# A change to a kernel

A Trainium2 kernel in raw Bass. Each change is traced through the code before it is run; then its result is given, and at the end why.

## The inputs

From the reference program:

~~~python
kernel_name = 'mk_macaron_d1_jaxref_r8_043eac'
_drawn_inputs = setup_inputs
def setup_inputs(seed: int=0):
    np.random.seed(seed)
    _w = jnp.asarray
    def _L0_attn_setup():
        import jax, jax.numpy as jnp
        import numpy as np
        from jax import lax
        N_EMBD = 128
        N_HEAD = 16
        HEAD_DIM = N_EMBD // N_HEAD
        EPS = 1e-06
        B, T = (4, 256)
        def _feature_map(x):
            return jax.nn.elu(x) + 1.0
        key = jax.random.key(seed)
        ks = jax.random.split(key, 5)
        scale = 1.0 / np.sqrt(N_EMBD)
        return {'x': jax.random.normal(ks[0], (B, T, N_EMBD), jnp.float32), 'W_attn': jax.random.normal(ks[1], (N_EMBD, 3 * N_EMBD), jnp.float32) * scale, 'b_attn': jax.random.normal(ks[2], (3 * N_EMBD,), jnp.float32) * 0.01, 'W_proj': jax.random.normal(ks[3], (N_EMBD, N_EMBD), jnp.float32) * scale, 'b_proj': jax.random.normal(ks[4], (N_EMBD,), jnp.float32) * 0.01}
    _L0_attn_in = _L0_attn_setup()
    def _L0_ffn_setup():
        import jax, jax.numpy as jnp
        import numpy as np
        B, S = (4, 64)
        H = 128
        I = 352
        E = 8
        K = 2
        IS = 176
        key = jax.random.key(seed)
        ks = jax.random.split(key, 8)
        def init(k, shape, fan_in):
            return (jax.random.normal(k, shape, jnp.float32) / np.sqrt(fan_in)).astype(jnp.float32)
        return {'hidden_states': jax.random.normal(ks[0], (B, S, H), jnp.float32), 'gate_w': init(ks[1], (H, E), H), 'Wg': init(ks[2], (E, H, I), H), 'Wu': init(ks[3], (E, H, I), H), 'Wd': init(ks[4], (E, I, H), I), 'Sg': init(ks[5], (H, IS), H), 'Su': init(ks[6], (H, IS), H), 'Sd': init(ks[7], (IS, H), IS)}
    _L0_ffn_in = _L0_ffn_setup()
    _d = {'L0_attn_x': _L0_attn_in['x'], 'L0_attn_W_attn': _L0_attn_in['W_attn'], 'L0_attn_b_attn': _L0_attn_in['b_attn'], 'L0_attn_W_proj': _L0_attn_in['W_proj'], 'L0_attn_b_proj': _L0_attn_in['b_proj'], 'L0_ffn_gate_w': _L0_ffn_in['gate_w'], 'L0_ffn_Wg': _L0_ffn_in['Wg'], 'L0_ffn_Wu': _L0_ffn_in['Wu'], 'L0_ffn_Wd': _L0_ffn_in['Wd'], 'L0_ffn_Sg': _L0_ffn_in['Sg'], 'L0_ffn_Su': _L0_ffn_in['Su'], 'L0_ffn_Sd': _L0_ffn_in['Sd']}
    _x0 = _d['L0_attn_x']
    _d['L0_attn_x'] = jax.random.normal(jax.random.fold_in(jax.random.key(seed), 1), (32, 256, 128), dtype=_x0.dtype)
    del _x0
    return _d
def setup_inputs(seed=0):
    import zlib
    import numpy as np
    out = dict(_drawn_inputs(seed))
    spreads = {}
    factors = {'L0_attn_b_attn': 3.526, 'L0_attn_b_proj': 3.795}
    for name, (base, spread) in spreads.items():
        noise = np.random.default_rng([zlib.crc32(name.encode()), seed]).standard_normal(out[name].shape)
        drawn = base * np.exp(spread * noise) if base else spread * noise
        out[name] = jnp.asarray(drawn.astype(out[name].dtype))
    for name, factor in factors.items():
        out[name] = (out[name] * factor).astype(out[name].dtype)
    return out
~~~

## The kernel

This version passes the check below. Parts that the changes do not touch are left out, as marked.

~~~python
import math
from contextlib import ExitStack
import concourse.bass as bass
from concourse import mybir
F32, F16, I32, U32 = mybir.dt.float32, mybir.dt.float16, mybir.dt.int32, mybir.dt.uint32
ALU = mybir.AluOpType
ACT = mybir.ActivationFunctionType
AX = mybir.AxisListType
P = 128
D = 128
E = 8
K = 2
# ... lines 13 to 15 left out
T = B * S
TILE = P
NJ = 4
GT = NJ * TILE
NG = T // GT
HEADS, HD = 16, 8
BLK = 256
HALVES = BLK // P
NBLK = T * K // BLK + E
# ... lines 25 to 33 left out
SX, SWT, SH, SY, SBIAS = 10, 8, 2, 4, 10
# ... lines 35 to 39 left out
VD = HD + 1
KVW = HEADS * HD * VD
PHASES = 5
LAST = 4
MERGED = 12
COMPLETE = 10
XE = 4
ROWS_AHEAD = 4
def macaron(nc, x, w_attn, b_attn, w_proj, b_proj, gate_w, wg, wu, wd, sg, su, sd, out):
    ctx = ExitStack()
    with ctx:
        def sb(name, shape, dt=F32):
            return ctx.enter_context(nc.sbuf_tensor(name, shape, dt))
        def ps(name, shape, dt=F32):
            return ctx.enter_context(nc.psum_tensor(name, shape, dt))
        def sem(name):
            return ctx.enter_context(nc.semaphore(name))
# ... lines 57 to 59 left out
        PR = sb("PR", [P, NG * NJ * K])
# ... lines 61 to 69 left out
        WSIZE = E * NC * D
        space = sb("space", [P, 3 * WSIZE])
        expert_w = [space[:, w * WSIZE:(w + 1) * WSIZE] for w in range(3)]
        taken = [0]
        def reused(pattern, **sizes):
            n, at = 1, taken[0]
            for size in sizes.values():
                n *= size
            taken[0] += n
            return space[:, at:at + n].rearrange(pattern, **sizes)
# ... lines 80 to 90 left out
        before = sb("before", [P, P], F16)
# ... lines 92 to 130 left out
        past = sb("past", [P, NBLK], F16)
        eb = sb("eb", [P, NBLK])
        rowf = sb("rowf", [P, NBLK])
        block_row = sb("block_row", [P, NBLK])
        row_i = sb("row_i", [P, NBLK], I32)
        exp_i = sb("exp_i", [P, NBLK + 2], I32)
        xe = [sb(f"xe{v}", [P, HALVES, WORDS]) for v in range(XE)]
        eT = [sb(f"eT{u}", [P, 2, BLK], F16) for u in range(2)]
        esil = [sb(f"esil{u}", [P, NC * BLK]) for u in range(2)]
        eh32 = [sb(f"eh32{u}", [P, NC * BLK]) for u in range(2)]
        ehT = [sb(f"ehT{u}", [P, 2, NC, BLK], F16) for u in range(2)]
        ey = [sb(f"ey{u}", [P, HALVES, D]) for u in range(2)]
        places = sb("places", [P, NBLK * HALVES])
# ... lines 144 to 158 stand in the diff
        is_row = sb("is_row", [P, 2])
        ffn = [0]
        PSUM = ps("PSUM", [P, 8 * 512])
        def bank(n, m=1):
# ... lines 163 to 180 left out
        s_small_weights, s_first_tokens, s_tokens = sem("s_small_weights"), sem("s_first_tokens"), sem("s_tokens")
        s_filled, s_constants, s_weights_low, s_weights_high = sem("s_filled"), sem("s_constants"), sem("s_weights_low"), sem("s_weights_high")
        s_expert_weights, s_bias_zeroed = [sem(f"s_expert_weights{w}") for w in range(3)], sem("s_bias_zeroed")
        s_phase = sem("s_phase")
        s_gates_high, s_gates_low = sem("s_gates_high"), sem("s_gates_low")
        s_norm_high, s_norm_low, s_norm_turned, s_xT = sem("s_norm_high"), sem("s_norm_low"), sem("s_norm_turned"), sem("s_xT")
        s_logits, s_chosen, s_positions, s_placed_rows = sem("s_logits"), sem("s_chosen"), sem("s_positions"), sem("s_placed_rows")
        s_margin, s_tanh = sem("s_margin"), sem("s_tanh")
        s_shared_gates, s_shared_ups, s_shared_silu, s_shared_hidden, s_shared_high, s_shared_low, s_shared_out, s_shared_added = (
            sem("s_shared_gates"), sem("s_shared_ups"), sem("s_shared_silu"), sem("s_shared_hidden"), sem("s_shared_high"), sem("s_shared_low"), sem("s_shared_out"), sem("s_shared_added"))
        s_scattered = [sem(f"s_scattered{v}") for v in range(ROWS_AHEAD)]
        s_row_words, s_second_tokens = sem("s_row_words"), sem("s_second_tokens")
        s_row_ends, s_padded, s_tables = sem("s_row_ends"), sem("s_padded"), sem("s_tables")
        s_fresh, s_fresh_turned, s_fresh_T, s_fresh_sums = sem("s_fresh"), sem("s_fresh_turned"), sem("s_fresh_T"), sem("s_fresh_sums")
        s_offsets, s_offsets_turned, s_offsets_T, s_block_sums = (
            sem("s_offsets"), sem("s_offsets_turned"), sem("s_offsets_T"), sem("s_block_sums"))
        s_block_rows = [sem(f"s_block_rows{v}") for v in range(XE)]
        s_block_turned, s_block_T, s_block_products, s_block_silu, s_block_hidden, s_block_high, s_block_low, s_block_out, s_block_results, s_block_places = (
            sem("s_block_turned"), sem("s_block_T"), sem("s_block_products"), sem("s_block_silu"), sem("s_block_hidden"), sem("s_block_high"), sem("s_block_low"),
            sem("s_block_out"), sem("s_block_results"), sem("s_block_places"))
# ... lines 201 to 209 stand in the diff
        s_y, s_y_high, s_y_turned, s_yaT, s_projected, s_attention_added = (
            sem("s_y"), sem("s_y_high"), sem("s_y_turned"), sem("s_yaT"), sem("s_projected"), sem("s_attention_added"))
        s_stored = sem("s_stored")
        def wait(eng, s, v):
            if not isinstance(v, int) or v > 0:
                eng.wait_ge(s, v)
        def phase_end(eng, n):
            eng.drain().then_inc(s_phase, 1)
            eng.wait_ge(s_phase, PHASES * n)
        def pairs(eng, first, last, step, tail=2, head=2):
            for n in range(first, first + head):
                step(n, n % 2)
            with eng.Fori(0, (last - first - head - tail) // 2) as i:
                step(i * 2 + (first + head), 0)
                step(i * 2 + (first + head + 1), 1)
            for n in range(last - tail, last):
                step(n, n % 2)
        def fours(eng, first, last, step):
            for n in range(first, first + XE):
                step(n, n % XE)
            with eng.Fori(0, (last - first - 2 * XE) // XE) as i:
                for v in range(XE):
                    step(i * XE + (first + XE + v), v)
            for n in range(last - XE, last):
                step(n, n % XE)
# ... lines 235 to 265 left out
        def cols(n, width, at=0, size=None):
            return bass.ds(n * width + at, width if size is None else size)
        def X3(n):
            return X[:, cols(n, GT)].rearrange("p (j d) -> p j d", j=NJ)
        block = ctx.enter_context(nc.Block())
        @block.sync
        def _(sp):
            def tokens(ap, g):
                return ap[g * GT:(g + 1) * GT, :].rearrange("(j p) d -> p j d", p=P)
            sp.dma_start(X3(0), tokens(x, 0)).then_inc(s_first_tokens, 16)
            sp.dma_start(X3(1), tokens(x, 1)).then_inc(s_first_tokens, 16)
# ... lines 277 to 287 left out
            for g in range(2, 4):
                sp.dma_start(X3(g), tokens(x, g)).then_inc(s_second_tokens, 16)
            for g in range(4, NG):
                sp.dma_start(X3(g), tokens(x, g)).then_inc(s_tokens, 16)
# ... lines 292 to 299 left out
            def pads(f):
                wait(sp, s_row_ends, f + 1)
# ... lines 302 to 308 left out
            def load_block(f):
                def step(n, v):
                    if isinstance(n, int) and n == (f + 1) * NBLK - 1:
                        sp.wait_ge(s_block_rows[v], (n - v) * (16 // XE))
                        sp.drain().then_inc(s_block_rows[v], 16)
                        return
                    m = n - f * NBLK
                    wait(sp, s_block_T, n - (XE - 1))
                    wait(sp, s_block_places, n - (XE - 1))
                    if isinstance(m, int) and m < XE:
                        at = first_rows[m]
                    else:
                        at = sp.value_load(row_i[0:1, bass.ds(m, 1)], min_val=0, max_val=ROWS - BLK)
                    sp.dma_start(xe[v][:, :, :], routed[bass.ds(at, BLK), :].rearrange("(p h) w -> p h w", p=P)
                                 ).then_inc(s_block_rows[v], 16)
# ... lines 324 to 334 stand in the diff
                             pad_rows[:, :, :]).then_inc(s_padded, 16)
            for f in range(2):
                pads(f)
                sp.wait_ge(s_tables, f + 1)
                first_rows = [sp.value_load(row_i[0:1, m:m + 1], min_val=0, max_val=ROWS - BLK) for m in range(XE)]
# ... lines 340 to 390 stand in the diff
        @block.gpsimd
        def _(pool):
            pool.memset(bias_f[:, :], 0.0)
# ... lines 394 to 404 left out
            pool.memset(exp_i[:, NBLK:NBLK + 2], 0)
# ... lines 406 to 436 left out
            def scatter(n, u):
                pool.wait_ge(s_placed_rows, n + 1)
                pool.wait_ge(s_row_words, n + 1)
                pool.tensor_tensor(ticket[:, u:u + 1], ones32[:, 0:1], ones32[:, 0:1], ALU.mult).then_inc(s_ticket, 1)
# ... lines 441 to 444 left out
            def results(n, u):
                if isinstance(n, int) and n in (NBLK - 1, 2 * NBLK - 1):
                    pool.drain().then_inc(s_carrier, 1)
                    return
                pool.wait_ge(s_block_results, n + 1)
                pool.tensor_tensor(carrier[:, u:u + 1], ones32[:, 0:1], ones32[:, 0:1], ALU.mult).then_inc(s_carrier, 1)
                for h in range(HALVES):
                    pool.indirect_dma_start(result, bass.IndirectOffsetOnAxis(ap=eidx[u][:, h:h + 1], axis=0),
                                            ey[u][:, h, :], None, bounds_check=K * T - 1, oob_is_err=False
                                            ).then_inc(s_results[u], 16)
            def low(n, dst, slot, high, s_high, s_low):
                pool.wait_ge(s_high, n + 1)
                pool.tensor_tensor(dst, xn[:, slot, :, :], high, ALU.subtract).then_inc(s_low, 1)
            def outer(m, q, a):
                pool.wait_ge(s_features, m * 2 + (q + 1))
                k4 = qk[:, q, a, D:2 * D].rearrange("p (h j i) -> p h j i", h=HEADS, j=1).to_broadcast([P, HEADS, VD, HD])
# ... lines 461 to 472 stand in the diff
                ffn[0] = f
                if f == 0:
                    fours(pool, 0, NG, scatter)
                else:
                    def step(m, u, route, attend, ready, settle):
# ... lines 478 to 489 stand in the diff
                            outer(m + 2, 0, 0)
                            outer(m + 2, 0, 1)
                        if settle:
# ... lines 493 to 498 stand in the diff
                phase_end(pool, 2 * f + 1)
# ... lines 500 to 505 stand in the diff
            def part(dst, src):
                return act.activation(dst, src, ACT.Copy, scale=float(2 ** SWT))
            def expert_weights(w, b):
                if not isinstance(w, int):
# ... lines 510 to 513 left out
                for dst, src in weight_parts(w, b):
                    last = part(dst[0], src)
                last.then_inc(s_weights_high, 1)
            def normalize(dst, slot, g):
                xs = X3(g)
                for j in range(NJ):
                    act.activation(dst[:, j, :], xs[:, j, :], ACT.Identity, scale=rstd[:, slot, j:j + 1],
                                   bias=shift[:, slot, j:j + 1])
                act.drain()
            def norm_first(g, v, known):
                act.wait_ge(s_deviations, known)
                wait(act, s_norm_low, g)
                normalize(PXN, v, g)
            def high_first(g, v):
                wait(act, s_scattered[v], (g - v) * (16 * K * NJ // ROWS_AHEAD))
                act.activation(row[v][:, :, 0:D // 2].bitcast(F16), PXN, ACT.Copy).then_inc(s_norm_high, 1)
            def norm(n, u, g):
                act.wait_ge(s_deviations, g + (NG + 3))
                normalize(xn[:, 0, :, :], 0, g)
            def high(n, u, g):
                act.wait_ge(s_scattered[u], (g - u) * (16 * K * NJ // 2) + 16 * K * NJ * NG // ROWS_AHEAD)
                act.activation(row[u][:, :, 0:D // 2].bitcast(F16), xn[:, 0, :, :], ACT.Copy).then_inc(s_norm_high, 1)
            def evacuate(n, u):
                act.wait_ge(s_norm_turned, n + 1)
                act.activation(xT[u][:, :, :], PT[:, :].rearrange("p (a t) -> p a t", a=2), ACT.Copy).then_inc(s_xT, 1)
            def shared_silu(n, c):
                act.wait_ge(s_shared_gates, n * UNITS + (c + 1))
                act.activation(ssil[:, c, :], PS[ffn[0]][c][0][0:SW, :], ACT.Silu,
                               scale=2.0 ** -(SX + SWT)).then_inc(s_shared_silu, 1)
            def shared_high(n):
                act.wait_ge(s_shared_hidden, n * UNITS + UNITS)
                wait(act, s_shared_out, n)
                act.activation(shT[:, 0, :, :], HIDDEN[ffn[0]], ACT.Copy).then_inc(s_shared_high, 1)
            def tanh(n):
                act.wait_ge(s_margin, n + 1)
                act.activation(th[:, :], margin[:, :], ACT.Tanh, scale=0.5 * 2.0 ** -(SX + SWT)).then_inc(s_tanh, 1)
            def words(n, v, g, added=None):
# ... lines 551 to 556 left out
                if not isinstance(n, int) or n >= ROWS_AHEAD:
                    act.activation(row[v][:, :, WORDS - 2], row[v][:, :, WORDS - 2], ACT.Copy,
                                   bias=float((2 if ffn[0] else ROWS_AHEAD) * K * GT))
                act.drain()
                pr = PR[:, cols(g, NJ * K)].rearrange("p (j k) -> p j k", k=K)
                for k in range(K):
                    last = act.activation(pr[:, :, k], th[:, :], ACT.Copy, scale=0.5 - k, bias=0.5)
                last.then_inc(s_row_words, 1)
            def norm_high(m):
                act.wait_ge(s_deviations, m + (NG + 1))
                normalize(xn[:, 1, :, :], 1, m)
                act.activation(xa[:, 0, :, :], xn[:, 1, :, :], ACT.Copy).then_inc(s_attn_high, 1)
            def norm_evacuate(m):
                act.wait_ge(s_attn_turned, m + 1)
                act.activation(xaT[:, :, :], PT[:, :].rearrange("p (a t) -> p a t", a=2), ACT.Copy).then_inc(s_xaT, 1)
            def features(m, q):
                act.wait_ge(s_qkv_products, m * NJ + (2 * q + 2))
                act.activation(expo[:, q, :, :], PQKV[:, :, 0:2 * D], ACT.Exp, scale=2.0 ** -SF, bias=exp_shift[:, :])
                for a in range(2):
# ... lines 576 to 588 stand in the diff
                act.wait_ge(s_y_turned, m + 1)
                act.activation(yaT[:, 0, :], PT32[:, :], ACT.Copy, scale=float(2 ** SY)).then_inc(s_y_high, 1)
            def silu(n, u):
                act.wait_ge(s_block_products, n + 1)
                act.activation(esil[u][:, :], PSUM[:, 1536 * u:1536 * u + 768], ACT.Silu,
                               scale=2.0 ** -(SX + SWT)).then_inc(s_block_silu, 1)
            def hi(n, u):
                act.wait_ge(s_block_hidden, n + 1)
                act.activation(ehT[u][:, 0, :, :], eh32[u][:, :].rearrange("p (c t) -> p c t", c=NC), ACT.Copy
                               ).then_inc(s_block_high, 1)
            def results(n, u):
                act.wait_ge(s_block_out, n + 1)
                wait(act, s_results[u], res_value(n, u))
                wait(act, s_carrier, n - 1)
                act.activation(eidx[u][:, :], places[:, cols(n - ffn[0] * NBLK, HALVES)], ACT.Copy)
                act.activation(ey[u][:, :, :], PE_Y[:, 0:BLK].rearrange("p (h d) -> p h d", h=HALVES), ACT.Copy,
                               scale=0.5 * 2.0 ** -(SH + SWT)).then_inc(s_block_results, 1)
            def res_value(n, u):
                return (n - u) * (16 * HALVES // 2) - 16 * HALVES * u * ffn[0]
            def experts(f):
                n0, n1 = f * NBLK, (f + 1) * NBLK
                def step(n, u):
                    silu(n, u)
                    hi(n - 1, 1 - u)
                    results(n - 2, u)
# ... lines 614 to 627 left out
                act.drain().then_inc(s_block_results, 1)
            def attention_weights():
# ... lines 630 to 633 left out
                act.activation(bias[:, :], bias_f[:, :], ACT.Copy, scale=2.0 ** SBIAS).then_inc(s_weights_high, 1)
# ... lines 635 to 661 left out
            def streams(m, u, route, attend, ready, settle):
                n = m + NG
                if settle:
                    words(n - 1, 1 - u, m - 1, m if route else None)
# ... lines 666 to 676 stand in the diff
                if route:
                    norm(n, u, m)
                    high(n, u, m)
                if ready:
# ... lines 681 to 683 left out
                if ready:
                    features(m + 2, 0)
                if route:
                    evacuate(n, u)
                if ready:
# ... lines 689 to 691 left out
            ffn[0] = 0
# ... lines 693 to 695 left out
            for w, n in ((GW, E), (SGW, FS), (SUW, FS)):
                last = part(w[:, 0, :], small_w[:, o:o + n])
                o += n
            last.then_inc(s_gates_high, 1)
            norm_first(0, 0, known(0))
            high_first(0, 0)
            evacuate(0, 0)
            part(SDW[0:SW, 0, :], small_w[0:SW, o + 4 * D:o + 4 * D + SC * D]).then_inc(s_weights_high, 1)
# ... lines 704 to 709 stand in the diff
            phase_end(act, 3)
            experts(1)
            phase_end(act, 4)
        @block.tensor
        def _(pe):
# ... lines 715 to 718 left out
            def transpose_group(src, s):
                for part in range(2):
                    for j in range(NJ):
                        mm = pe.transpose(PT[:, part * GT + j * P:part * GT + (j + 1) * P], src(part, j), ident[:, :])
                mm.then_inc(s, 1)
            def transposes(n, u, m=None, ready=False):
                pe.wait_ge(s_norm_low, n + 1)
                if m is None:
                    wait(pe, s_xT, n)
# ... lines 728 to 732 left out
            def logits(n, u, read=0):
                pe.wait_ge(s_xT, n + 1)
                if ffn[0] == 0:
                    wait(pe, s_placed_rows, n)
# ... lines 737 to 754 left out
            def gates(n, u):
                wait(pe, s_shared_silu, n * UNITS)
# ... lines 757 to 760 left out
            def ups(n, u):
                wait(pe, s_shared_low, n)
# ... lines 763 to 766 left out
            def positions(n, read=0):
                pe.wait_ge(s_chosen, n + 1)
                wait(pe, s_sums_read, read)
# ... lines 770 to 790 left out
            def down(n, m=None):
                pe.wait_ge(s_shared_low, n + 1)
                if m is None:
                    wait(pe, s_shared_added, n)
# ... lines 795 to 803 left out
            def attention_transposes(m):
                pe.wait_ge(s_attn_low, m + 1)
                if not isinstance(m, int) or m > 1:
                    pe.wait_ge(s_yaT, m - 1)
                else:
                    wait(pe, s_xaT, m)
                transpose_group(lambda part, j: xa[:, part, j, :], s_attn_turned)
            def qkv_products(m, q, a):
                j = 2 * q + a
                if q == 0:
# ... lines 814 to 816 left out
                    else:
                        wait(pe, s_qkv_parts, m * 2)
                        wait(pe, s_features, m * 2)
# ... lines 820 to 826 left out
            def running_sums(m, q, a):
                j = 2 * q + a
                pe.wait_ge(s_outer, m * NJ + (j + 1))
                wait(pe, s_sums_read, m * NJ + j)
# ... lines 831 to 844 left out
            def project(m):
                if not isinstance(m, int) or m > 1:
                    pe.wait_ge(s_shared_added, m + (NG - 1))
                else:
                    wait(pe, s_attention_added, m)
# ... lines 850 to 858 left out
            def block_transposes(n, v):
                pe.wait_ge(s_block_rows[v], (n - v) * (16 // XE) + 16)
                wait(pe, s_block_T, n)
# ... lines 862 to 872 left out
            def block_gate_up(n, u, e, ahead=None, v=0):
                pe.wait_ge(s_block_T, n + 1)
                wait(pe, s_block_hidden, n - 1)
# ... lines 876 to 883 left out
            def block_down(n, u, e):
                pe.wait_ge(s_block_low, n + 1)
                wait(pe, s_block_results, n)
# ... lines 887 to 893 left out
            def experts(f):
                n0, n1 = f * NBLK, (f + 1) * NBLK
                PASS = 2 * XE
                def step(m, v, e, turn=True, down=True, read=True):
                    n, u, w = m + n0, v % 2, (v + 1) % XE
                    if turn:
                        block_transposes(n + 1, w)
                    block_gate_up(n, u, e[v], m + 1 if read else None, w)
                    if read:
                        e[w] = number(w)
                    if down:
                        block_down(n - 2, u, e[v - 2])
# ... lines 906 to 946 left out
            def streams(m, u, route, attend, ready, settle):
                n = m + NG
                if settle:
                    last = isinstance(m, int) and m >= NG - 1
# ... lines 951 to 1007 left out
        def _(dve):
            def low(dst, src, high, scale):
                return dve.scalar_tensor_tensor(out=dst, in0=src, scalar=float(2 ** scale), in1=high,
                                                op0=ALU.mult, op1=ALU.subtract)
# ... lines 1012 to 1021 left out
            def moments(slot, g):
                xs = X3(g)
                for j in range(NJ):
                    dve.bn_stats(stats[:, slot, j, :], xs[:, j, :])
                dve.drain()
                for j in range(NJ):
                    dve.bn_aggr(mv[:, slot, j, :], stats[:, slot, j, :])
            def deviations(count, first=0, last=2):
                q = slice(first, last)
                v, y, a, h = var[:, q, :], rstd[:, q, :], newton[:, q, :], shift[:, q, :]
                dve.drain()
                dve.tensor_scalar(v, mv[:, q, :, 1], EPS_LN, KAPPA * 2.0 ** (-2 * SX), ALU.add, ALU.mult)
                dve.drain()
                dve.tensor_scalar(y.bitcast(I32), v.bitcast(I32), -0.5, float(0x5f3759df), ALU.mult, ALU.add)
                dve.drain()
                dve.tensor_tensor(a, y, y, ALU.mult)
                dve.drain()
                dve.tensor_tensor(a, a, v, ALU.mult)
                dve.drain()
                dve.scalar_tensor_tensor(out=h, in0=a, scalar=R1, in1=a, op0=ALU.add, op1=ALU.mult)
                dve.drain()
                dve.scalar_tensor_tensor(out=y, in0=h, scalar=R2, in1=y, op0=ALU.add, op1=ALU.mult)
                dve.drain()
                dve.tensor_tensor(a, y, y, ALU.mult)
                dve.drain()
                dve.scalar_tensor_tensor(out=a, in0=a, scalar=-0.5 / KAPPA, in1=v, op0=ALU.mult, op1=ALU.mult)
                dve.drain()
                dve.scalar_tensor_tensor(out=y, in0=a, scalar=1.5, in1=y, op0=ALU.add, op1=ALU.mult)
                dve.drain()
                dve.scalar_tensor_tensor(out=shift[:, q, :], in0=mv[:, q, :, 0], scalar=-1.0, in1=y, op0=ALU.mult,
                                         op1=ALU.mult).then_inc(s_deviations, count)
            def choose(n, u, g):
                wait(dve, s_row_words, n)
# ... lines 1055 to 1069 left out
                dve.tensor_tensor(chosen[:, :, :], pick[:, 0, :, :], pick[:, 1, :, :], ALU.add).then_inc(s_chosen, 1)
            def place(n, u, g):
# ... lines 1072 to 1081 left out
                wait(dve, s_ticket, n - 1)
                dve.tensor_reduce(idx[u][:, :, :], pk[:, :, :, :], AX.X, ALU.max).then_inc(s_placed_rows, 1)
            def shared(n, c):
                dve.wait_ge(s_shared_silu, n * UNITS + (c + 1))
                dve.wait_ge(s_shared_ups, n * UNITS + (c + 1))
                dve.scalar_tensor_tensor(out=HIDDEN[ffn[0]][:, c, :], in0=PS[ffn[0]][c][1][0:SW, :], scalar=2.0 ** (SH - SX - SWT),
                                         in1=ssil[:, c, :], op0=ALU.mult, op1=ALU.mult).then_inc(s_shared_hidden, 1)
            def shared_low(n):
                dve.wait_ge(s_shared_high, n + 1)
                low(shT[:, 1, :, :], HIDDEN[ffn[0]], shT[:, 0, :, :], 0).then_inc(s_shared_low, 1)
            def shared_add(n, g):
                dve.wait_ge(s_shared_out, n + 1)
                xg = X[:, cols(g, GT)]
                dve.scalar_tensor_tensor(out=xg, in0=POS[ffn[0]], scalar=0.5 * 2.0 ** -(SH + SWT), in1=xg,
                                         op0=ALU.mult, op1=ALU.add).then_inc(s_shared_added, 1)
# ... lines 1097 to 1128 left out
            def block_mult(n, u):
                dve.wait_ge(s_block_silu, n + 1)
                at = 1536 * u + NC * BLK
                dve.scalar_tensor_tensor(out=eh32[u][:, :], in0=PSUM[:, at:at + NC * BLK], scalar=2.0 ** (SH - SX - SWT),
                                         in1=esil[u][:, :], op0=ALU.mult, op1=ALU.mult).then_inc(s_block_hidden, 1)
            def block_in(n, v, m):
                dve.wait_ge(s_block_turned, n + 1)
                dve.tensor_copy(eT[v % 2][:, :, :], PE_T[:, 0:2 * BLK].rearrange("p (a t) -> p a t", a=2)).then_inc(s_block_T, 1)
                dve.scalar_tensor_tensor(out=places[:, cols(m, HALVES)], in0=xe[v][:, :, WORDS - 1], scalar=eb[:, bass.ds(m, 1)],
                                         in1=xe[v][:, :, WORDS - 2], op0=ALU.not_equal, op1=ALU.add).then_inc(s_block_places, 1)
            def block_low(n, u):
                dve.wait_ge(s_block_high, n + 1)
                low(ehT[u][:, 1, :, :], eh32[u][:, :].rearrange("p (c t) -> p c t", c=NC), ehT[u][:, 0, :, :], 0
                    ).then_inc(s_block_low, 1)
            def experts(f):
                n0, n1 = f * NBLK, (f + 1) * NBLK
                def step(n, v, ahead=True, merge=None):
                    u = v % 2
                    if ahead:
                        block_in(n + 1, (v + 1) % XE, n + 1 - n0)
                    if merge is not None:
                        combine_last(*merge, 0)
                    block_low(n - 1, 1 - u)
                    block_mult(n, u)
                    if merge is not None:
                        dve.drain()
                        combine_last(*merge, 1)
                block_in(n0, 0, 0)
                block_in(n0 + 1, 1, 1)
                block_mult(n0, 0)
# ... lines 1159 to 1199 stand in the diff
                                         op0=ALU.min, op1=ALU.max).then_inc(s_features, 1)
            def attend(m, q, a):
                j = 2 * q + a
                dve.wait_ge(s_running_sums, m * NJ + (j + 1))
                q4 = qk[:, q, a, 0:D].rearrange("p (h j i) -> p h j i", h=HEADS, j=1).to_broadcast([P, HEADS, VD, HD])
                dve.tensor_tensor(prod[:, a, :].rearrange("p (h j i) -> p h j i", h=HEADS, j=VD),
                                  PKV[:, :].rearrange("p (h j i) -> p h j i", h=HEADS, j=VD), q4, ALU.mult).then_inc(s_sums_read, 1)
                dve.drain()
                dve.tensor_reduce(num[:, j, :, :], prod[:, a, :].rearrange("p (h j i) -> p h j i", h=HEADS, j=VD),
                                  AX.X, ALU.add)
            def divide(m):
                dve.drain()
                dve.tensor_scalar(rden[:, :, :], num[:, :, :, HD], EPS_DEN * 4.0 ** SF, None, ALU.add)
# ... lines 1213 to 1215 left out
                dve.tensor_tensor(y32[:, :, :].rearrange("p j (h i) -> p j h i", h=HEADS), num[:, :, :, 0:HD],
                                  rden[:, :, :].rearrange("p j (h i) -> p j h i", i=1).to_broadcast([P, NJ, HEADS, HD]),
                                  ALU.mult).then_inc(s_y, 1)
            def y_low(m):
                dve.wait_ge(s_y_high, m + 1)
                low(yaT[:, 1, :], PT32[:, :], yaT[:, 0, :], SY).then_inc(s_yaT, 1)
# ... lines 1222 to 1226 left out
            def down_weights():
                dve.wait_ge(s_weights_high, 1)
                o = E + 2 * FS + 4 * D
                low(SDW[0:SW, 1, :], small_w[0:SW, o:o + SC * D], SDW[0:SW, 0, :], SWT).then_inc(s_weights_low, 1)
# ... lines 1231 to 1289 left out
            deviations(1, 0, 1)
            moments(1, 1)
            dve.wait_ge(s_gates_high, 1)
            o = 0
            for w, n in ((GW, E), (SGW, FS), (SUW, FS)):
                last = low(w[:, 1, :], small_w[:, o:o + n], w[:, 0, :], SWT)
                o += n
            last.then_inc(s_gates_low, 1)
# ... lines 1298 to 1301 left out
            moments(2, 2)
            moments(3, 3)
            choose(0, 0, 0)
            groups(dve, first_ffn)
# ... lines 1306 to 1311 stand in the diff
                end = isinstance(m, int) and m == NG
# ... lines 1313 to 1322 stand in the diff
                    attend(m + 1, 0, 1)
                if settle:
                    shared(n - 1, 1)
# ... lines 1326 to 1333 left out
                        ends()
                        tables(1)
                    shared_low(n - 1)
# ... lines 1337 to 1344 stand in the diff
                    features(m + 2, 1)
                if attending:
                    divide(m + 1)
                if settle:
                    shared_add(n - 1, m - 1)
                if route:
                    choose(n, u, m)
                if attending:
                    y_low(m + 1)
                if ready:
                    attend(m + 2, 0, 0)
# ... lines 1356 to 1372 stand in the diff
    import numpy as _np
    import concourse.bacc as _bacc
    from concourse import mybir as _mybir
# ... lines 1376 to 1387 left out
    return r.results[0]["out_0_dram"].reshape(B, S, D)
~~~

## The check

Each version is built for the chip and then run in the instruction-level simulator with its race detector on. The run must end, and the outputs must be finite and agree with the reference within bounds. A version can fail by a data race, a semaphore race, a deadlock, NaN or inf, wrong values, a read of memory that it has not written, or a refusal by the build. The simulator fills memory that was never written with NaN and refuses most reads of bytes that still belong to an earlier tile.

## Change 1, to the kernel above

~~~diff
--- before.py
+++ after.py
@@ -144,15 +144,14 @@
         eidx = [sb(f"eidx{u}", [P, HALVES], U32) for u in range(2)]
         carrier = sb("carrier", [P, 2])
         ticket = sb("ticket", [P, ROWS_AHEAD])
-        Y = [reused("p (j k d) -> p j k d", j=NJ, k=K, d=D) for u in range(2)]
-        YL = [space[:, u * K * GT:(u + 1) * K * GT].rearrange("p (j k d) -> p j k d", j=NJ, k=K) for u in range(LAST)]
+        YL = [reused("p (j k d) -> p j k d", j=NJ, k=K, d=D) for u in range(LAST)]
         xa = sb("xa", [P, 2, NJ, D], F16)
         xaT = sb("xaT", [P, 2, GT], F16)
         expo = sb("expo", [P, 2, 2, 2 * D])
         qk = sb("qk", [P, 2, 2, 2 * D])
         val = sb("val", [P, 2, 2, HEADS, VD])
         kv = reused("p (q a w) -> p q a w", q=2, a=2, w=KVW)
-        num = reused("p (j h v) -> p j h v", j=NJ, h=HEADS, v=VD)
+        num = sb("num", [P, NJ, HEADS, VD])
         rden = sb("rden", [P, NJ, HEADS])
         y32 = reused("p (j d) -> p j d", j=NJ, d=D)
         yaT = sb("yaT", [P, 2, GT], F16)
@@ -201,9 +200,8 @@
         s_carrier = sem("s_carrier")
         s_ticket = sem("s_ticket")
         s_results = [sem("s_results0"), sem("s_results1")]
-        s_Y = [sem("s_Y0"), sem("s_Y1")]
         s_YL = [sem(f"s_YL{u}") for u in range(LAST)]
-        s_combined, s_weighed, s_deviations = sem("s_combined"), sem("s_weighed"), sem("s_deviations")
+        s_combined, s_deviations = sem("s_combined"), sem("s_deviations")
         s_attn_high, s_attn_low, s_attn_turned, s_xaT = sem("s_attn_high"), sem("s_attn_low"), sem("s_attn_turned"), sem("s_xaT")
         s_qkv_products, s_qkv_parts, s_features, s_outer, s_running_sums, s_sums_read = (
             sem("s_qkv_products"), sem("s_qkv_parts"), sem("s_features"), sem("s_outer"), sem("s_running_sums"), sem("s_sums_read"))
@@ -324,11 +322,48 @@
                 return step
             def results(g):
                 return result[bass.ds(g * (GT * K), GT * K), :].rearrange("(p j k) d -> p j k d", p=P, k=K)
-            def load_results(g, u):
-                wait(sp, s_combined, g - 1)
-                sp.dma_start(Y[u], results(g)).then_inc(s_Y[u], 16)
             def load_last(g, u):
                 sp.dma_start(YL[u], results(g)).then_inc(s_YL[u], 16)
+            def store(g):
+                sp.wait_ge(s_combined, g + (NG + 1))
+                sp.dma_start(out[bass.ds(g * GT, GT), :].rearrange("(j p) d -> p j d", p=P), X3(g)).then_inc(s_stored, 16)
+            def landed(f, g):
+                if not isinstance(g, int):
+                    sp.wait_ge(s_block_results, g * NJ + (f * NBLK + COMPLETE + 3))
+                    return
+                for u in range(2):
+                    sp.wait_ge(s_results[u], 16 * HALVES * (f * (NBLK // 2 - u) + COMPLETE // 2 + 1 - u + g * (NJ // 2)))
+            def merged(f, g, u):
+                landed(f, g)
+                load_last(g, u)
+                if f and (not isinstance(g, int) or g >= 2):
+                    store(g - 2)
+            def expert_loads(f):
+                block_of = load_block(f)
+                for n in range(XE):
+                    block_of(f * NBLK + n, n)
+                with sp.Fori(0, LAST - 1) as i:
+                    for v in range(XE):
+                        block_of(i * XE + (f * NBLK + XE + v), v)
+                for g in range(LAST):
+                    for v in range(XE):
+                        block_of(f * NBLK + LAST * XE + g * XE + v, v)
+                        if v == 2:
+                            merged(f, g, g)
+                with sp.Fori(0, MERGED // LAST - 1) as i:
+                    for u in range(LAST):
+                        for v in range(XE):
+                            block_of(i * (LAST * XE) + (f * NBLK + 2 * LAST * XE + u * XE + v), v)
+                            if v == 2:
+                                merged(f, i * LAST + (LAST + u), u)
+                for g in range(MERGED, MERGED + 2):
+                    for v in range(XE):
+                        block_of(f * NBLK + LAST * XE + g * XE + v, v)
+                        if v == 2:
+                            merged(f, g, g % LAST)
+                sp.drain().then_inc(s_phase, 1)
+                for g in range(MERGED + 2, NG):
+                    merged(f, g, g % LAST)
             sp.wait_ge(s_filled, 1)
             for e in range(E):
                 sp.dma_start(routed[E * REGION + e * BLK:E * REGION + (e + 1) * BLK, :].rearrange("(p h) w -> p h w", p=P),
@@ -340,51 +375,7 @@
                 sp.drain().then_inc(s_phase, 1)
                 for v in range(ROWS_AHEAD):
                     sp.wait_ge(s_scattered[v], scattered(f, v))
-                if f == 0:
-                    fours(sp, 0, NBLK, load_block(0))
-                    sp.drain().then_inc(s_phase, 1)
-                    for u in range(2):
-                        sp.wait_ge(s_results[u], 16 * HALVES * (NBLK // 2 - u))
-                    pairs(sp, 0, NG, load_results)
-            def store(g):
-                sp.wait_ge(s_combined, g + (NG + 1))
-                sp.dma_start(out[bass.ds(g * GT, GT), :].rearrange("(j p) d -> p j d", p=P), X3(g)).then_inc(s_stored, 16)
-            def landed(g):
-                if not isinstance(g, int):
-                    sp.wait_ge(s_block_results, g * NJ + (NBLK + COMPLETE + 3))
-                    return
-                for u in range(2):
-                    sp.wait_ge(s_results[u], 16 * HALVES * (NBLK // 2 - u + COMPLETE // 2 + 1 - u + g * (NJ // 2)))
-            def merged(g, u, stored=True):
-                landed(g)
-                load_last(g, u)
-                if stored:
-                    store(g - 2)
-            block_of = load_block(1)
-            for n in range(XE):
-                block_of(NBLK + n, n)
-            with sp.Fori(0, LAST - 1) as i:
-                for v in range(XE):
-                    block_of(i * XE + (NBLK + XE + v), v)
-            for g in range(LAST):
-                for v in range(XE):
-                    block_of(NBLK + LAST * XE + g * XE + v, v)
-                    if v == 2:
-                        merged(g, g, g >= 2)
-            with sp.Fori(0, MERGED // LAST - 1) as i:
-                for u in range(LAST):
-                    for v in range(XE):
-                        block_of(i * (LAST * XE) + (NBLK + 2 * LAST * XE + u * XE + v), v)
-                        if v == 2:
-                            merged(i * LAST + (LAST + u), u)
-            for g in range(MERGED, MERGED + 2):
-                for v in range(XE):
-                    block_of(NBLK + LAST * XE + g * XE + v, v)
-                    if v == 2:
-                        merged(g, g % LAST)
-            sp.drain().then_inc(s_phase, 1)
-            for g in range(MERGED + 2, NG):
-                merged(g, g % LAST)
+                expert_loads(f)
             for g in range(NG - 2, NG):
                 store(g)
             sp.wait_ge(s_stored, 16 * NG)
@@ -461,12 +452,6 @@
                 v4 = val[:, q, a, :, :].rearrange("p h (j i) -> p h j i", i=1).to_broadcast([P, HEADS, VD, HD])
                 pool.tensor_tensor(kv[:, q, a, :].rearrange("p (h j i) -> p h j i", h=HEADS, j=VD), k4, v4, ALU.mult
                                    ).then_inc(s_outer, 1)
-            def combine(g, u):
-                pool.wait_ge(s_weighed, g - 1)
-                for k in range(K):
-                    pool.tensor_tensor(X3(g), X3(g), Y[u][:, :, k, :], ALU.add)
-                    last = pool.drain()
-                last.then_inc(s_combined, 1)
             def row_low(n, u):
                 low(n, row[u][:, :, D // 2:D].bitcast(F16), 0, row[u][:, :, 0:D // 2].bitcast(F16), s_norm_high, s_norm_low)
             for f in range(2):
@@ -478,12 +463,10 @@
                         if attend:
                             pool.wait_ge(s_deviations, m + (NG + 3))
                             outer(m + 1, 1, 0)
-                        if ready:
+                        if ready and not (isinstance(m, int) and m == -2):
                             low(m + 2, xa[:, 1, :, :], 1, xa[:, 0, :, :], s_attn_high, s_attn_low)
                         if attend:
                             outer(m + 1, 1, 1)
-                        if ready and not (isinstance(m, int) and m in (-2, NG - 3)):
-                            combine(m + 3, 1 - u)
                         if route:
                             row_low(m + NG, u)
                         if ready:
@@ -493,6 +476,7 @@
                             scatter(m + (NG - 1), 1 - u)
                     for q in range(2):
                         pool.memset(val[:, q, :, :, HD:VD], 1.0)
+                    pool.drain()
                     streams_of(pool, step)
                 for v in range(ROWS_AHEAD):
                     pool.wait_ge(s_scattered[v], scattered(f, v))
@@ -500,6 +484,8 @@
                 pairs(pool, f * NBLK, (f + 1) * NBLK, results)
                 for u in range(2):
                     pool.wait_ge(s_results[u], 16 * HALVES * (NBLK // 2 - u) * (f + 1))
+                if f == 0:
+                    low(0, xa[:, 1, :, :], 1, xa[:, 0, :, :], s_attn_high, s_attn_low)
                 phase_end(pool, 2 * f + 2)
         @block.scalar
         def _(act):
@@ -576,13 +562,6 @@
                     last = act.activation(val[:, q, a, :, 0:HD], PG[a][:, 2 * D:3 * D].rearrange("p (h j) -> p h j", h=HEADS),
                                           ACT.Copy, scale=2.0 ** -SF)
                 last.then_inc(s_qkv_parts, 1)
-            def weigh(g, u):
-                act.wait_ge(s_Y[u], (g - u) * (16 // 2) + 16)
-                for k in range(K):
-                    for j in range(NJ):
-                        last = act.activation(Y[u][:, j, k, :], Y[u][:, j, k, :], ACT.Copy,
-                                              scale=PR[:, cols(g, NJ * K, j * K + k, 1)])
-                last.then_inc(s_weighed, 1)
             def residual(m):
                 act.activation(X[:, bass.ds((m + 1) * GT - GT, GT)], POS[1], ACT.Copy, scale=2.0 ** -(SY + SWT)).then_inc(s_attention_added, 1)
             def y_high(m):
@@ -666,11 +645,9 @@
                 elif route:
                     act.wait_ge(s_projected, m + 1)
                     residual(m)
-                if ready and not (isinstance(m, int) and m in (-2, NG - 3)):
-                    weigh(m + 3, 1 - u)
                 if settle:
                     shared_silu(n - 1, 0)
-                if ready:
+                if ready and not (isinstance(m, int) and m == -2):
                     norm_high(m + 2)
                 if settle:
                     shared_silu(n - 1, 1)
@@ -704,6 +681,7 @@
             groups(act, first_ffn)
             phase_end(act, 1)
             experts(0)
+            norm_high(0)
             phase_end(act, 2)
             ffn[0] = 1
             streams_of(act, streams)
@@ -1159,41 +1137,34 @@
                 block_in(n0 + 2, 2, 2)
                 block_low(n0, 0)
                 block_mult(n0 + 1, 1)
-                plain = LAST if f else (NBLK - 4) // XE
-                with dve.Fori(0, plain) as i:
+                with dve.Fori(0, LAST) as i:
                     for b in range(XE):
                         step(i * XE + (n0 + 2 + b), (2 + b) % XE)
-                if f:
-                    with dve.Fori(0, MERGED // LAST) as i:
-                        for g in range(LAST):
-                            for b in range(XE):
-                                step(i * (LAST * XE) + (n0 + LAST * XE + 2 + g * XE + b), (2 + b) % XE, merge=(i * LAST + g, g, b))
-                    for b in range(XE):
-                        step(n0 + (LAST + MERGED) * XE + 2 + b, (2 + b) % XE, merge=(MERGED, 0, b))
+                with dve.Fori(0, MERGED // LAST) as i:
+                    for g in range(LAST):
+                        for b in range(XE):
+                            step(i * (LAST * XE) + (n0 + LAST * XE + 2 + g * XE + b), (2 + b) % XE, merge=(i * LAST + g, g, b))
+                for b in range(XE):
+                    step(n0 + (LAST + MERGED) * XE + 2 + b, (2 + b) % XE, merge=(MERGED, 0, b))
                 step(n1 - 2, 2, ahead=False)
                 block_low(n1 - 2, 0)
                 dve.drain().then_inc(s_block_T, 1)
                 dve.drain().then_inc(s_block_hidden, 1)
                 dve.drain().then_inc(s_block_low, 1)
                 dve.drain().then_inc(s_block_places, 1)
-            def combine_first(g):
-                dve.wait_ge(s_Y[g], 16)
-                xs = X3(g)
-                for k in range(K):
-                    for j in range(NJ):
-                        dve.scalar_tensor_tensor(out=xs[:, j, :], in0=Y[g][:, j, k, :],
-                                                 scalar=PR[:, cols(g, NJ * K, j * K + k, 1)], in1=xs[:, j, :],
-                                                 op0=ALU.mult, op1=ALU.add)
-                    last = dve.drain()
-                last.then_inc(s_combined, 1)
             def combine_last(g, u, j, k):
                 if j == 0 and k == 0:
-                    dve.wait_ge(s_YL[u], (g - u) * (16 // LAST) + 16)
+                    dve.wait_ge(s_YL[u], (g - u) * (16 // LAST) + (16 + ffn[0] * (16 * NG // LAST)))
                 x1 = X3(g)[:, j, :]
                 last = dve.scalar_tensor_tensor(out=x1, in0=YL[u][:, j, k, :], scalar=PR[:, cols(g, NJ * K, j * K + k, 1)],
                                                 in1=x1, op0=ALU.mult, op1=ALU.add)
                 if j == NJ - 1 and k == K - 1:
                     last.then_inc(s_combined, 1)
+            def combine_rest(g):
+                for k in range(K):
+                    for j in range(NJ):
+                        combine_last(g, g % LAST, j, k)
+                    dve.drain()
             def features(m, q):
                 dve.wait_ge(s_qkv_parts, m * 2 + (q + 1))
                 dve.scalar_tensor_tensor(out=qk[:, q, :, :], in0=expo[:, q, :, :], scalar=2.0 ** SF, in1=PQKV[:, :, 0:2 * D],
@@ -1306,6 +1277,8 @@
             shared_add(NG - 1, NG - 1)
             phase_end(dve, 1)
             experts(0)
+            moments(1, 0)
+            deviations(1)
             phase_end(dve, 2)
             def streams(m, u, route, attending, ready, settle):
                 n = m + NG
@@ -1313,10 +1286,8 @@
                 if route:
                     dve.wait_ge(s_attention_added, m + 1)
                     moments(0, m)
-                if route or ready:
+                if (route or ready) and not (isinstance(m, int) and m == -2):
                     deviations(1)
-                if isinstance(m, int) and m == -2:
-                    combine_first(1)
                 if settle:
                     shared(n - 1, 0)
                 if attending:
@@ -1337,8 +1308,9 @@
                 if ready:
                     features(m + 2, 0)
                 if ready and not (isinstance(m, int) and m == NG - 3):
-                    dve.wait_ge(s_combined, m + 4)
                     moments(1, m + 3)
+                if isinstance(m, int) and m < 1:
+                    combine_rest(m + (MERGED + 3))
                 if attending:
                     attend(m + 1, 1, 1)
                 if ready:
@@ -1356,17 +1328,12 @@
             ffn[0] = 1
             for u in range(2):
                 dve.tensor_scalar(row[u][:, :, WORDS - 2], row[u][:, :, WORDS - 2], float(-K * (T - 2 * GT)), None, ALU.add)
-            combine_first(0)
-            moments(1, 0)
             streams_of(dve, streams)
             phase_end(dve, 3)
             experts(1)
             phase_end(dve, 4)
             for g in range(MERGED + 1, NG):
-                for k in range(K):
-                    for j in range(NJ):
-                        combine_last(g, g % LAST, j, k)
-                    dve.drain()
+                combine_rest(g)
 _INS = ['L0_attn_x', 'L0_attn_W_attn', 'L0_attn_b_attn', 'L0_attn_W_proj', 'L0_attn_b_proj', 'L0_ffn_gate_w',
         'L0_ffn_Wg', 'L0_ffn_Wu', 'L0_ffn_Wd', 'L0_ffn_Sg', 'L0_ffn_Su', 'L0_ffn_Sd']
 def kernel(**inputs):
~~~

### Trace

1. Hunks in order.
- Buffers: `Y` goes, `YL` is cut by `reused`, and `num` moves from `space` to its own tensor.
- Semaphores: `s_Y` and `s_weighed` go.
- SP: `landed`, `merged` and `expert_loads` take `f`, so layer 0 also loads results into `YL` during its expert blocks. `load_results` and its `pairs` go.
- Pool: `combine` goes, a drain follows the `val` memsets, `low(0, ...)` moves to after the layer 0 expert results, and the m=-2 `low` is skipped.
- ACT: `weigh` goes, and `norm_high(0)` moves to after `experts(0)`.
- DVE `experts`: the merge loops now run for both f. `combine_first` goes, the `s_YL` wait gains an `ffn[0]` term, and `combine_rest` is new.
- DVE main: `moments(1, 0)` and `deviations(1)` follow `experts(0)`. In `streams` the `s_combined` wait goes and `combine_rest(m + (MERGED + 3))` is called for m < 1. The final loop calls `combine_rest`.

2. Sizes. x is 32 x 256, so T = 8192, GT = 512, NG = 16 and NBLK = 8192*2/256 + 8 = 72. I = 352 gives NC = 3, WSIZE = 8*3*128 = 3072, and `space` holds 9216 floats per partition. The printed `reused` tensors are `YL` 4*1024 = 4096, `kv` 4*1152 = 4608 and `y32` 512, together 9216, an exact fit. Lines 80 to 90 and 92 to 130 are left out, so another `reused` tensor there cannot be excluded. `num` costs 2304 bytes outside `space`; the total cannot be formed.

3. Does `YL` collide with the weight staging in `space` during layer 0? The first load follows `merged(0, 0)`, whose `landed` waits `s_results[0] >= 32*6` and `s_results[1] >= 32*5`. Those increments come from pool `results`, issued after pool's `phase_end(pool, 1)`, and every engine's contribution to that phase follows its first-ffn work. The staging reads are over. `kv` and `y32` are now disjoint from `YL`, so pool's `outer` in the streams does not overwrite groups 13 to 15.

4. Are the rows of group g complete when it is loaded? The layer 0 count for u=0 is 6 + 2g and for u=1 is 5 + 2g, which covers blocks 0 to 10 + 4g. For g=15 that is block 70, the last real one, as `results` skips n = 71. For a loop index, `s_block_results >= 4g + 13` means ACT reached block 4g+12, past its waits on `s_results` for even blocks up to 4g+10 and odd ones up to 4g+9. Whether layer 0's block table has the completion order this needs lies in left-out lines 1097 to 1128.

5. Layer 0 does no `store`, so what keeps `load_last(g+4)` off a `YL` slot that DVE still reads? DVE merges group g in steps 18+4g to 21+4g. SP loads group g+4 after block 4g+34, whose `wait(sp, s_block_T, n - (XE - 1))` needs 4g+31, with the same value for `s_block_places`. DVE supplies these in step 4g+29, after the merge and its drains. For the tail, group 14 waits on block 66's results, while slot 2's former group 10 ended in step 61; group 15 waits on block 70, while group 11 ended in step 65. The slots are safe without `s_combined`.

6. The SP block indices for f=0: 0..3, then 4..15, then 16..31 with groups 0..3, then 32..63 with groups 4..11, then 64..71 with groups 12 and 13. Block 71 takes the special branch. Groups 14 and 15 follow the drain. Each slot's semaphore receives exactly four loads, 64 in all.

7. DVE waits in `experts(0)`. With `ffn[0]` 0, group g in slot u waits (g-u)*4 + 16: group 0 waits 16, group 4 waits 32, group 12 in slot 0 waits 64. All are reachable. DVE merges groups 0 to 12 there, since `merge=(MERGED, 0, b)` is the last.

8. The moved layer-norm work. `moments(1, 0)` reads X group 0, merged long before, and `deviations(1)` gives the count NG+1. `norm_high(0)` waits `m + (NG + 1)` = 17 and raises `s_attn_high` to 1; pool's `low(0, ...)` waits 1. DVE raises the count before `phase_end(dve, 2)` and ACT consumes it before `phase_end(act, 2)`, so there is no cycle. The m=-2 copies are skipped on DVE, ACT and pool alike, which keeps the counts equal.

9. The remaining groups 13, 14 and 15 of layer 0 fall to `if isinstance(m, int) and m < 1: combine_rest(m + (MERGED + 3))`. At m=-2 g = 13, at m=-1 g = 14, at m=0 g = 15. Which `ffn[0]` do they see? DVE's main code sets `ffn[0] = 1` just before `streams_of(dve, streams)`, and `combine_last` reads it as the instructions are built: `dve.wait_ge(s_YL[u], (g - u) * (16 // LAST) + (16 + ffn[0] * (16 * NG // LAST)))`. For g=13, u=1 the value is 48 + 16 + 64 = 128.

10. Can `s_YL[1]` reach 128 by then? Layer 0 loads groups 1, 5, 9 and 13 into slot 1, giving 64. The next four increments are layer 1's loads of the same groups. SP reaches them only after `pads(1)`, which waits `s_row_ends >= 2`, and after `sp.wait_ge(s_tables, f + 1)` = 2. The printed DVE streams code calls `ends()` and `tables(1)` under `settle`, later in the same stream. At m=-2 DVE has not got there.

11. Could another increment rescue it? `then_inc(s_YL[u], 16)` stands only in `load_last`. No printed line in DVE `streams` sets `ffn[0]` back to 0, and that value must be 1 for `HIDDEN[ffn[0]]` in layer 1. DVE therefore waits on SP's layer 1 loads, and SP waits on DVE's layer 1 tables. ACT, TensorE and pool then stop on DVE's missing counts.

12. The final `combine_rest` calls for layer 1 want 128 too, which is right there; only the layer 0 leftovers use the wrong base. Of the open points, `space` fits exactly and the table order is unseen, while the cycle over `s_YL[1]` arises on every schedule. The forecast is a hang at the start of the layer 1 streams.

Verdict before the run: it deadlocks (chance of passing: 4 in 100).

### Result

The version deadlocked.

~~~text
DeadlockException: Deadlock detected!
simulate(): machine quiescent with 48 timeline(s) still parked — deadlock:
  core 0 I-1147: parked on SemWait { wait: SyncWait { sync_type: semaphore, id: 138, ant_name: Some("s_row_ends"), wait_mode: sem_ge_imm, wait_value: Some(2), wait_reg: None }, receive_overhead_ns: 0 }
  core 0 I-12560: parked on SemWait { wait: SyncWait { sync_type: semaphore, id: 168, ant_name: Some("s_YL1"), wait_mode: sem_ge_imm, wait_value: Some(128), wait_reg: None }, receive_overhead_ns: 7 }
  core 0 I-2755: parked on SemWait { wait: SyncWait { sync_type: semaphore, id: 172, ant_name: Some("s_deviations"), wait_mode: sem_ge_imm, wait_value: Some(18), wait_reg: None }, receive_overhead_ns: 8 }
  core 0 I-3779: parked on SemWait { wait: SyncWait { sync_type: semaphore, id: 172, ant_name: Some("s_deviations"), wait_mode: sem_ge_imm, wait_value: Some(18), wait_reg: None }, receive_overhead_ns: 8 }
[cut]
~~~

## Trying a fix

Steps 9 and 10 found it: `s_YL1` parked at 128 is group 13 of layer 0 given layer 1's base, and `s_row_ends` at 2 is SP in `pads(1)`. The printed lines, cut after four timelines, also show two `s_deviations` waits at 18. The leftovers need layer 0's base.

~~~diff
--- before.py
+++ after.py
@@ -1153,7 +1153,8 @@
                 dve.drain().then_inc(s_block_low, 1)
                 dve.drain().then_inc(s_block_places, 1)
-            def combine_last(g, u, j, k):
+            def combine_last(g, u, j, k, f=None):
                 if j == 0 and k == 0:
-                    dve.wait_ge(s_YL[u], (g - u) * (16 // LAST) + (16 + ffn[0] * (16 * NG // LAST)))
+                    layer = ffn[0] if f is None else f
+                    dve.wait_ge(s_YL[u], (g - u) * (16 // LAST) + (16 + layer * (16 * NG // LAST)))
                 x1 = X3(g)[:, j, :]
                 last = dve.scalar_tensor_tensor(out=x1, in0=YL[u][:, j, k, :], scalar=PR[:, cols(g, NJ * K, j * K + k, 1)],
@@ -1161,8 +1162,8 @@
                 if j == NJ - 1 and k == K - 1:
                     last.then_inc(s_combined, 1)
-            def combine_rest(g):
+            def combine_rest(g, f):
                 for k in range(K):
                     for j in range(NJ):
-                        combine_last(g, g % LAST, j, k)
+                        combine_last(g, g % LAST, j, k, f)
                     dve.drain()
             def features(m, q):
@@ -1311,5 +1312,5 @@
                     moments(1, m + 3)
                 if isinstance(m, int) and m < 1:
-                    combine_rest(m + (MERGED + 3))
+                    combine_rest(m + (MERGED + 3), 0)
                 if attending:
                     attend(m + 1, 1, 1)
@@ -1334,5 +1335,5 @@
             phase_end(dve, 4)
             for g in range(MERGED + 1, NG):
-                combine_rest(g)
+                combine_rest(g, 1)
 _INS = ['L0_attn_x', 'L0_attn_W_attn', 'L0_attn_b_attn', 'L0_attn_W_proj', 'L0_attn_b_proj', 'L0_ffn_gate_w',
         'L0_ffn_Wg', 'L0_ffn_Wu', 'L0_ffn_Wd', 'L0_ffn_Sg', 'L0_ffn_Su', 'L0_ffn_Sd']
~~~

Groups 13, 14 and 15 of layer 0 now wait for 64 on slots 1, 2 and 3, which SP's layer 0 loads supply without any layer 1 table. Layer 1's tail still waits for 128. No count or buffer changes. The remaining risk is what the hang hid: the layer 0 block order in left-out lines, or a race in the streams. The printed orderings hold, so a pass is likely. Chance of passing: 85 in 100.

The patched version passed the check.

The patched version passes, so the mended waits cure the fault, and no layer 0 merge of groups 13 to 15 waits on layer 1 loads any more. The order of layer 0's blocks, which the forecast left to unprinted lines, caused no failure in the check; the patched version was not run on a chip. The patch gives up no overlap and no part of the change, and the final merges keep their count of 128. No other printed place needs the same mend.

## Why change 1 failed

The deciding rule follows from the code: a wait can be met only if enough increments can be issued without the waiting engine's own later progress. In the kernel before the change `combine_last` served only layer 1, with base 16 and no layer term, so the layer flag could not pick a wrong base. The Trainium skill's page on debugging hangs lists unsatisfiable semaphore waits as a cause, so a chip would hang too.

The trace in hindsight. The forecast of a hang was right. Steps 9, 10 and 11 decided it, and they hold: the build-time value of `ffn[0]`, the count that layer 0 supplies, and the loop through SP's layer 1 tables.

Step 4 left the block order to unprinted lines and step 2 left other `reused` tensors open. The patched version keeps the same `YL` layout, `landed` counts and loads and passes, so the check found no fault in them.

To carry over. When a helper that picks its semaphore base from a build-time layer flag is reused for work deferred past the point where the flag changes, compute the wait at each call site with the flag's value there. Compare it with the increments that can arrive without any later progress of the waiting engine.
